# A change to a kernel

A Trainium2 kernel in Tile for eight cores. Each change is traced through the code before it is run; then its result is given, and at the end why.

## The inputs

From the reference program:

~~~python
kernel_name = 'mk_xattn_seq_d2_seqx_r4_cb2633'
~~~

The reference program's inputs, by name, type and shape, before any split over the cores:

~~~text
x: bfloat16 [32, 112, 512]
ctx_2048: bfloat16 [32, 375, 512]
mask_Bx1xSxS2_ff0: bfloat16 [32, 1, 112, 375]
L0_xattn_Wq: bfloat16 [512, 512]
L0_xattn_bq: bfloat16 [512]
L0_xattn_Wk: bfloat16 [512, 128]
L0_xattn_bk: bfloat16 [128]
L0_xattn_Wv: bfloat16 [512, 128]
L0_xattn_bv: bfloat16 [128]
L0_xattn_Wo: bfloat16 [512, 512]
L0_xattn_bo: bfloat16 [512]
L0_xattn_gamma: bfloat16 [512]
L0_xattn_beta: bfloat16 [512]
L1_xattn_Wq: bfloat16 [512, 512]
L1_xattn_bq: bfloat16 [512]
L1_xattn_Wk: bfloat16 [512, 128]
L1_xattn_bk: bfloat16 [128]
L1_xattn_Wv: bfloat16 [512, 128]
L1_xattn_bv: bfloat16 [128]
L1_xattn_Wo: bfloat16 [512, 512]
L1_xattn_bo: bfloat16 [512]
L1_xattn_gamma: bfloat16 [512]
L1_xattn_beta: bfloat16 [512]
~~~

## The kernel

This version passes the check below.

~~~python
from concourse import masks, mybir
B16 = mybir.dt.bfloat16
F32 = mybir.dt.float32
ALU = mybir.AluOpType
ACTF = mybir.ActivationFunctionType
ET = mybir.EngineType
NB, L, S, H = 4, 112, 375, 512
NC, SC = 3, 125
CSHIFT = 65.0
EPS = 1e-6
HL = L // 2
def input_shard_spec():
    return {
        "x": (("core_a", "core_b", "hbm"), None, None),
        "ctx_2048": (("core_a", "core_b", "hbm"), None, None),
        "mask_Bx1xSxS2_ff0": (("core_a", "core_b", "hbm"), None, None, None),
    }
def kernel(tc, ins, outs):
    nc = tc.nc
    out = outs[0]
    x_d, ctx_d, mask_d = ins["x"], ins["ctx_2048"], ins["mask_Bx1xSxS2_ff0"]
    W = [{k: ins[f"L{l}_xattn_{k}"] for k in ("Wq", "bq", "Wk", "bk", "Wv", "bv", "Wo", "bo", "gamma", "beta")}
         for l in range(2)]
    V, P, A, PE = nc.vector, nc.gpsimd, nc.scalar, nc.tensor
    with tc.sbuf_pool(name="res", bufs=1) as res, \
         tc.sbuf_pool(name="wk", bufs=2) as wk, \
         tc.sbuf_pool(name="pp", bufs=12) as ppool, \
         tc.psum_pool(name="ps_s", bufs=3) as ps_s, \
         tc.psum_pool(name="ps_m", bufs=2) as ps_m, \
         tc.manual_schedule(engines={ET.PE, ET.DVE, ET.Activation, ET.Pool}):
        ctx = [res.tile([128, NC, H], B16, name=f"ctx{b}") for b in range(NB)]
        xin = [res.tile([L, H], B16, name=f"xin{b}") for b in range(NB)]
        wq = [res.tile([128, 4, H], B16, name=f"wq{l}") for l in range(2)]
        wqp = [res.tile([128, 4, 4, 128], B16, name=f"wqp{l}") for l in range(2)]
        wkk = [res.tile([128, 4, 128], B16, name=f"wk{l}") for l in range(2)]
        wv = res.tile([128, 4, 2, 128], B16, name="wv")
        wo = [res.tile([128, 4, H], B16, name=f"wo{l}") for l in range(2)]
        brow = res.tile([10, 128], B16, name="brow")
        mrow = res.tile([NB, S], B16, name="mrow")
        vecs = {(k, l): res.tile([L, H], B16, name=f"{k}{l}b") for k in ("bo", "gamma", "beta") for l in range(2)}
        junk = res.tile([128, 512], B16, name="junk")
        def wview(a):
            return a[:, :].rearrange("(k p) n -> p k n", p=128)
        dq = nc.sync.dma_start
        cview = [ctx_d[b].rearrange("(c s) d -> s c d", s=SC) for b in range(NB)]
        dq(out=ctx[0][0:SC, 0, :], in_=cview[0][:, 0, :])
        A.dma_start(out=xin[0][:], in_=x_d[0])
        dq(out=wkk[0][:], in_=wview(W[0]["Wk"]))
        A.dma_start(out=wq[0][:], in_=wview(W[0]["Wq"]))
        for l in range(2):
            dq(out=brow[4 * l:4 * l + 4, :].rearrange("j (g d) -> j g d", d=16),
               in_=W[l]["bq"][:].rearrange("(g j d) -> j g d", j=4, d=16))
            dq(out=brow[8 + l:9 + l, :], in_=W[l]["bv"][:].unsqueeze(0))
        dq(out=mrow[:], in_=mask_d[:, 0, 0, :])
        dq(out=ctx[0][0:SC, 1:3, :], in_=cview[0][:, 1:3, :])
        for l in range(2):
            dq(out=wv[:, :, l, :], in_=wview(W[l]["Wv"]))
        dq(out=ctx[1][0:SC], in_=cview[1])
        dq(out=xin[1][:], in_=x_d[1])
        def load_wo(l):
            v = W[l]["Wo"][:, :].rearrange("(g j d) n -> g d j n", j=4, d=16)
            for g in range(8):
                dq(out=wo[l][16 * g:16 * g + 16, :, :], in_=v[g])
        load_wo(0)
        for k in ("bo", "gamma", "beta"):
            dq(out=vecs[k, 0][:], in_=W[0][k][:].partition_broadcast(L))
        for b in (2, 3):
            dq(out=ctx[b][0:SC], in_=cview[b])
            dq(out=xin[b][:], in_=x_d[b])
            if b == 2:
                dq(out=wkk[1][:], in_=wview(W[1]["Wk"]))
        dq(out=wq[1][:], in_=wview(W[1]["Wq"]))
        load_wo(1)
        for k in ("bo", "gamma", "beta"):
            dq(out=vecs[k, 1][:], in_=W[1][k][:].partition_broadcast(L))
        V.memset(junk[:], 0.0)
        A.preload_act_table(ACTF.Exp)
        ident = res.tile([128, 128], B16, name="ident")
        masks.make_identity(nc, ident[:])
        eo = res.tile([128, 2], F32, name="eo")
        ctxT = res.tile([128, 4, NB * NC, 128], B16, name="ctxT")
        K = res.tile([128, 2, NB, 2, NC, 128], B16, name="K")
        P.memset(ctxT[:, :, :, SC:128], 0.0)
        P.memset(K[:, :, :, :, :, SC:128].rearrange("p l b e c s -> p (l b e c) s"), 0.0)
        mhalf = res.tile([L, 1], F32, name="mhalf")
        P.memset(mhalf[:], -0.5)
        Vp = [res.tile([SC, NC, 2, 8, 32], B16, name=f"Vp{b}") for b in range(NB)]
        Q = [[res.tile([128, 4, L], B16, name=f"Q{l}{b}") for b in range(NB)] for l in range(2)]
        resid = [[res.tile([L, H], B16, name=f"r{l}{b}") for b in range(NB)] for l in range(2)]
        x1 = [res.tile([L, H], B16, name=f"x1{b}") for b in range(NB)]
        O = [[res.tile([128, 448], B16, name=f"O{l}{b}") for b in range(NB)] for l in range(2)]
        Rc = res.tile([128, 16, 2, 7], F32, name="Rc")
        bT = res.tile([128, 10], F32, name="bT")
        bvT = [res.tile([128, L], B16, name=f"bvT{l}") for l in range(2)]
        bobc = [res.tile([L, H], F32, name=f"bobc{l}") for l in range(2)]
        emb = res.tile([SC, NC, NB], B16, name="emb")
        emf = res.tile([SC, NC, NB], F32, name="emf")
        pieces = [(0, 0, L), (1, 0, L), (2, 0, L), (3, 0, HL), (3, HL, HL)]
        mine = [res.tile([n, H], B16, name=f"mine{i}") for i, (_, _, n) in enumerate(pieces)]
        every = [res.tile([n, 8, H], B16, name=f"every{i}") for i, (_, _, n) in enumerate(pieces)]
        wt = ps_m.tile([128, 448], F32, name="warm", tag="misc")
        for _ in range(5):
            PE.matmul(out=wt[:], lhsT=junk[:, 0:128], rhs=junk[:, 0:448], start=True, stop=True)
        idv = ident[:, :].rearrange("p (a e d) -> p a e d", e=2, d=16)
        for e in range(2):
            V.tensor_reduce(out=eo[:, e:e + 1], in_=idv[:, :, e, :], op=ALU.add, axis=mybir.AxisListType.XY)
        def mt(shape, dt, name):
            return ps_m.tile(shape, dt, name=name, tag="misc")
        def perm(l, j, eng):
            src = wq[l][:].rearrange("p k (g j d) -> p k g j d", j=4, d=16)[:, :, :, j, :]
            dst = wqp[l][:].rearrange("p k j (g d) -> p k j g d", d=16)[:, :, j, :, :]
            if eng is A:
                A.copy(out=dst, in_=src)
            else:
                eng.tensor_copy(out=dst, in_=src)
        def ctx_tr(m, b, c, i):
            for k in range(4):
                PE.transpose(out=m[:, i, k, 0:SC], in_=ctx[b][0:SC, c, 128 * k:128 * k + 128],
                             identity=ident[0:SC, 0:SC])
        def t_T(b, cs):
            m = mt([128, len(cs), 4, 128], B16, "mct")
            for i, c in enumerate(cs):
                ctx_tr(m, b, c, i)
            V.tensor_copy(out=ctxT[:, :, b * NC + cs[0]:b * NC + cs[-1] + 1, 0:SC].rearrange("p k c s -> p c k s"),
                          in_=m[:, :, :, 0:SC])
        def kmm(dst, l, b, c0, c1):
            for k in range(4):
                PE.matmul(out=dst, lhsT=wkk[l][:, k, :], rhs=ctxT[:, k, b * NC + c0:b * NC + c1, 0:SC],
                          start=(k == 0), stop=(k == 3))
        def t_K(l, b):
            m = mt([128, NC, SC], F32, "mk")
            kmm(m[:], l, b, 0, NC)
            ks = wk.tile([128, 1], F32, name="ks")
            kj = wk.tile([128, 75], F32, name="kj")
            V.tensor_scalar(out=kj[:], in0=m[:].rearrange("p c (a f) -> p (c a) f", f=5)[:, :, 2],
                            scalar1=1.0 / 75, scalar2=0.0, op0=ALU.mult, op1=ALU.add, accum_out=ks[:])
            kc = wk.tile([128, NC, SC], B16, name="kc")
            V.tensor_scalar(out=kc[:], in0=m[:], scalar1=ks[:], scalar2=None, op0=ALU.subtract)
            for e in range(2):
                V.tensor_scalar(out=K[:, l, b, e, :, 0:SC], in0=kc[:], scalar1=eo[:, e:e + 1], scalar2=None,
                                op0=ALU.mult)
        def t_V(b, cs):
            m = mt([128, len(cs), 2, 128], F32, "mv")
            for i, c in enumerate(cs):
                for k in range(4):
                    PE.matmul(out=m[:, i], lhsT=ctxT[:, k, b * NC + c, :], rhs=wv[:, k, :, :],
                              start=(k == 0), stop=(k == 3))
            for i, c in enumerate(cs):
                V.tensor_scalar(out=Vp[b][:, c, :, :, 0:16].rearrange("p l g d -> p (l g) d"),
                                in0=m[0:SC, i].rearrange("p l (g d) -> p (l g) d", d=16),
                                scalar1=emf[:, c, b:b + 1], scalar2=None, op0=ALU.mult)
        def em_fill(b):
            for c in range(NC):
                P.tensor_copy(out=Vp[b][:, c, :, :, 16:32].rearrange("p l g d -> p (l g) d"),
                              in_=emb[:, c, b:b + 1].unsqueeze(2).to_broadcast([SC, 16, 16]))
        def x_tr(m, src):
            for k in range(4):
                PE.transpose(out=m[:, k, :], in_=src[:, 128 * k:128 * k + 128], identity=ident[0:L, 0:L])
        xts = {}
        def t_xT(l, b):
            m = mt([128, 4, L], B16, "mxt")
            x_tr(m, xin[b] if l == 0 else x1[b])
            xt = wk.tile([128, 4, L], B16, name="xt")
            V.tensor_copy(out=xt[:], in_=m[:])
            xts[l, b] = xt
        def qmm(m, l, xt, j):
            for k in range(4):
                PE.matmul(out=m, lhsT=wqp[l][:, k, j, :], rhs=xt[:, k, :], start=(k == 0), stop=(k == 3))
        def qev(l, b, m, j0, j1):
            V.tensor_tensor(out=Q[l][b][:, j0:j1, :], in0=m,
                            in1=bT[:, 4 * l + j0:4 * l + j1].unsqueeze(2).to_broadcast([128, j1 - j0, L]),
                            op=ALU.add)
        def t_Q(l, b):
            xt = xts.pop((l, b))
            m = mt([128, 4, L], F32, "mq")
            for j in range(4):
                qmm(m[:, j, :], l, xt, j)
            qev(l, b, m[:], 0, 4)
        def t_BO(l):
            m = mt([L, H], F32, "mbo")
            for j in range(4):
                PE.matmul(out=m[:], lhsT=bvT[l][:], rhs=wo[l][:, j, :], start=(j == 0), stop=(j == 3))
            V.tensor_tensor(out=bobc[l][:], in0=m[:], in1=vecs["bo", l][:], op=ALU.add)
        def t_resid0(b):
            P.tensor_tensor(out=resid[0][b][:], in0=xin[b][:], in1=bobc[0][:], op=ALU.add)
        def t_OP(l, b, r0, n, dst, last=False):
            m = mt([n, H], F32, "mo")
            PE.matmul(out=m[:], lhsT=ident[0:L, r0:r0 + n], rhs=resid[l][b][:], start=True, stop=False)
            for j in range(4):
                if n == L:
                    lhsT = O[l][b][:, L * j:L * j + L]
                else:
                    o = 224 * (r0 // HL) + HL * j
                    lhsT = O[l][b][:, o:o + HL]
                PE.matmul(out=m[:], lhsT=lhsT, rhs=wo[l][:, j, :], start=False, stop=(j == 3))
            st = wk.tile([n, 6], F32, name="st")
            V.bn_stats(out=st[:], in_=m[:])
            mv = wk.tile([n, 2], F32, name="mvv")
            V.bn_aggr(out=mv[:], in_=st[:])
            rs = wk.tile([n, 1], F32, name="rs")
            P.tensor_scalar(out=rs[:], in0=mv[:, 1:2], scalar1=EPS, scalar2=None, op0=ALU.add)
            P.tensor_tensor(out=rs[:], in0=rs[:], in1=mhalf[0:n], op=ALU.pow)
            t = wk.tile([n, H], F32, name="t")
            V.scalar_tensor_tensor(out=t[:], in0=m[:], scalar=mv[:, 0:1], in1=vecs["gamma", l][0:n, :],
                                   op0=ALU.subtract, op1=ALU.mult)
            if last:
                V.scalar_tensor_tensor(out=dst[:], in0=t[:], scalar=rs[:, 0:1], in1=vecs["beta", l][0:n, :],
                                       op0=ALU.mult, op1=ALU.add)
            else:
                P.tensor_scalar(out=t[:], in0=t[:], scalar1=rs[:, 0:1], scalar2=None, op0=ALU.mult)
                P.tensor_tensor(out=dst[:], in0=t[:], in1=vecs["beta", l][0:n, :], op=ALU.add)
        def t_resid1(b):
            P.tensor_tensor(out=resid[1][b][:], in0=x1[b][:], in1=bobc[1][:], op=ALU.add)
        units = [(l, b, h, c) for l in range(2) for b in range(NB) for h in range(2) for c in range(NC)]
        NU = len(units)
        pt = {}
        def by_rows(l, b):
            return l == 1 and b == 3
        def scores(u):
            l, b, h, c = units[u]
            sa = [ps_s.tile([128, 2, 512], F32, name="sc", tag="sc") for _ in range(2)]
            for e in range(2):
                for r in range(4):
                    rows = slice(32 * r, 32 * r + 32)
                    if by_rows(l, b):
                        rhs = Q[l][b][rows, :, HL * h:HL * h + HL]
                    else:
                        rhs = Q[l][b][rows, 2 * h:2 * h + 2, :]
                    PE.matmul(out=sa[r // 2][:, r % 2, 224 * e:224 * e + 224], lhsT=K[rows, l, b, e, c, :], rhs=rhs,
                              start=True, stop=True, tile_position=(32 * r, 0), skip_group_check=True)
            return sa
        def exps(u, sa):
            pt[u] = []
            for i in range(2):
                p = ppool.tile([SC, 2, 448], B16, name="pt", tag="pt")
                A.activation(out=p[:], in_=sa[i][0:SC, :, 0:448], func=ACTF.Exp, bias=-CSHIFT, scale=0.25)
                pt[u].append(p)
        d1s = {}
        def av(g):
            l, b, h, _ = units[3 * g]
            t = mt([128, 448], F32, "nd")
            for c in range(NC):
                p = pt.pop(3 * g + c)
                for e in range(2):
                    for q in range(4):
                        PE.matmul(out=t[32 * q:32 * q + 32, 224 * e:224 * e + 224],
                                  lhsT=Vp[b][:, c, l, 2 * q + e, :], rhs=p[q // 2][:, q % 2, 224 * e:224 * e + 224],
                                  start=(c == 0 and e == 0), stop=(c == 2), tile_position=(0, 32 * q),
                                  skip_group_check=True)
            d1 = wk.tile([128, 2, 7, 32], F32, name="d1")
            V.transpose(out=d1[:].rearrange("p e m k -> p (e m k)"), in_=t[:])
            d1s[g] = d1
        def norm(g):
            l, b, h, _ = units[3 * g]
            d1 = d1s.pop(g)
            V.reciprocal(out=Rc[:, g], in_=d1[:, :, :, 16])
            ot = wk.tile([128, 7, 2, 16], B16, name="ot")
            V.tensor_tensor(out=ot[:].rearrange("p m e d -> p e m d"), in0=d1[:, :, :, 0:16],
                            in1=Rc[:, g].unsqueeze(3).to_broadcast([128, 2, 7, 16]), op=ALU.mult)
            V.transpose(out=O[l][b][:, 224 * h:224 * h + 224], in_=ot[:].rearrange("p m e d -> p (m e d)"))
        bg = {i: [] for i in range(NU + 1)}
        bg[0] += [(t_V, 0, (0, 1))]
        bg[1] += [(t_V, 0, (2,)), (t_T, 1, (0, 1))]
        bg[2] += [(t_T, 1, (2,)), (t_K, 0, 1), (em_fill, 1)]
        bg[3] += [(t_xT, 0, 1)]
        bg[4] += [(t_Q, 0, 1), (t_V, 1, (0, 1))]
        bg[5] += [(t_V, 1, (2,)), (t_BO, 0)] + [(t_resid0, b) for b in range(NB)]
        for b in (1, 2, 3):
            o, n = 6 * b, b + 1
            nl, nb = (0, n) if b < 3 else (1, 0)
            if b < 3:
                bg[o + 0] += [(t_T, n, (0, 1))]
                bg[o + 1] += [(t_T, n, (2,)), (t_K, nl, nb)]
                bg[o + 2] += [(em_fill, n), (t_xT, nl, nb), (t_OP, 0, b - 1, 0, L, x1[b - 1])]
                bg[o + 3] += [(t_Q, nl, nb)]
                bg[o + 4] += [(t_V, n, (0, 1)), (t_V, n, (2,))]
            else:
                bg[o + 1] += [(t_K, nl, nb)]
                bg[o + 2] += [(t_xT, nl, nb), (t_OP, 0, b - 1, 0, L, x1[b - 1])]
                bg[o + 3] += [(t_Q, nl, nb)]
                bg[o + 5] += [(t_BO, 1)]
        for j in range(4):
            bg[13 + j] += [(perm, 1, j, P)]
        for b in range(NB):
            o = 24 + 6 * b
            bg[o + 4] += [(t_resid1, b)]
            if b < 3:
                bg[o + 1] += [(t_K, 1, b + 1)]
                bg[o + 2] += [(t_xT, 1, b + 1)]
                bg[o + 3] += [(t_Q, 1, b + 1)]
            if b == 0:
                bg[o + 2] += [(t_OP, 0, 3, 0, L, x1[3])]
            else:
                bg[o + 2] += [(t_OP, 1, b - 1, 0, L, mine[b - 1])]
        bg[47] += [(t_OP, 1, 3, 0, HL, mine[3], True)]
        sends = {24 + 6 * (i + 1) + 4: i for i in range(3)}
        def warm(n):
            for _ in range(n):
                PE.matmul(out=wt[:], lhsT=junk[:, 0:128], rhs=junk[:, 0:448], start=True, stop=True)
        pm = ps_s.tile([128, 2, 4, 256], B16, name="p0", tag="sc")
        pk = ps_s.tile([128, 2, 512], F32, name="p1", tag="sc")
        px = ps_s.tile([128, 2, 4, 256], B16, name="p2", tag="sc")
        ctx_tr(pm, 0, 0, 0)
        A.copy(out=ctxT[:, :, 0, 0:SC], in_=pm[:, 0, :, 0:SC])
        for k in range(4):
            PE.transpose(out=px[:, 0, k, 0:L], in_=xin[0][:, 128 * k:128 * k + 128], identity=ident[0:L, 0:L])
        xt0 = wk.tile([128, 4, L], B16, name="xt")
        V.tensor_copy(out=xt0[:], in_=px[:, 0, :, 0:L])
        kmm(pk[:, 0, 0:SC], 0, 0, 0, 1)
        ks0 = wk.tile([128, 1], F32, name="ks")
        kj0 = wk.tile([128, 75], F32, name="kj")
        V.tensor_scalar(out=kj0[:, 0:25], in0=pk[:, 0, 0:SC].rearrange("p (a f) -> p a f", f=5)[:, :, 2],
                        scalar1=1.0 / 25, scalar2=0.0, op0=ALU.mult, op1=ALU.add, accum_out=ks0[:])
        def kev0(c, src):
            for e in range(2):
                V.tensor_scalar(out=K[:, 0, 0, e, c, 0:SC], in0=src, scalar1=ks0[:], scalar2=eo[:, e:e + 1],
                                op0=ALU.subtract, op1=ALU.mult)
        kev0(0, pk[:, 0, 0:SC])
        warm(4)
        mb = mt([128, 10], B16, "mb")
        PE.transpose(out=mb[:], in_=brow[:], identity=ident[0:10, 0:10])
        mm = mt([SC, NC, 4], B16, "mm")
        for c in range(NC):
            PE.transpose(out=mm[:, c, :], in_=mrow[:, SC * c:SC * c + SC], identity=ident[0:4, 0:4])
        perm(0, 0, V)
        perm(0, 1, A)
        V.tensor_copy(out=bT[:], in_=mb[:])
        A.activation(out=emb[:], in_=mm[:], func=ACTF.Exp)
        pq = ps_s.tile([128, 2, 512], F32, name="p3", tag="sc")
        for j in range(2):
            qmm(pq[:, 0, L * j:L * j + L], 0, xt0, j)
        qev(0, 0, pq[:, 0, 0:2 * L].rearrange("p (j l) -> p j l", l=L), 0, 2)
        mc1 = mt([128, 1, 4, 128], B16, "mct")
        ctx_tr(mc1, 0, 1, 0)
        A.copy(out=ctxT[:, :, 1, 0:SC], in_=mc1[:, 0, :, 0:SC])
        mc2 = mt([128, 1, 4, 128], B16, "mct")
        ctx_tr(mc2, 0, 2, 0)
        V.tensor_copy(out=ctxT[:, :, 2, 0:SC], in_=mc2[:, 0, :, 0:SC])
        sa = scores(0)
        exps(0, sa)
        mk1 = mt([128, SC], F32, "mk1")
        kmm(mk1[:], 0, 0, 1, 2)
        mk2 = mt([128, SC], F32, "mk2")
        kmm(mk2[:], 0, 0, 2, 3)
        kev0(1, mk1[:])
        V.tensor_copy(out=emf[:], in_=emb[:])
        em_fill(0)
        perm(0, 2, P)
        perm(0, 3, P)
        kev0(2, mk2[:])
        def t_Q0b():
            m = mt([128, 2, L], F32, "mq0")
            for j in range(2):
                qmm(m[:, j, :], 0, xt0, 2 + j)
            qev(0, 0, m[:], 2, 4)
            for l in range(2):
                P.tensor_copy(out=bvT[l][:], in_=bT[:, 8 + l:9 + l].to_broadcast([128, L]))
        bg[0] = bg[0] + [(t_Q0b,)]
        groups = [list(range(8))]
        with tc.collective(replica_groups=groups, shared_outs=[e[:] for e in every], sems=5) as cc:
            sems = cc.sems
            def send(i):
                cc.remote_dma_broadcast_einops(every[i][:], mine[i][:], remote_sem=sems[i],
                                               repeat="R p f -> S p R f")
            for u in range(NU):
                nxt = scores(u + 1) if u + 1 < NU else None
                if u > 0:
                    exps(u, sa)
                sa = nxt
                if u % 3 == 0 and u > 0:
                    av(u // 3 - 1)
                for t in bg[u]:
                    t[0](*t[1:])
                if u % 3 == 0 and u > 0:
                    norm(u // 3 - 1)
                if u in sends:
                    send(sends[u])
            send(3)
            av(NU // 3 - 1)
            norm(NU // 3 - 1)
            t_OP(1, 3, HL, HL, mine[4], True)
            send(4)
            for i in range(5):
                cc.wait_inc(sems[i], 16, acquire=[every[i][:]])
        ov = out.rearrange("(r b) l d -> b l r d", b=NB)
        for i, (b, r0, n) in enumerate(pieces):
            dq(out=ov[b][r0:r0 + n], in_=every[i][:])
~~~

## The check

Each version is built for the chip and then run in the instruction-level simulator with its race detector on. The run must end, and the outputs must be finite and agree with the reference within bounds. A version can fail by a data race, a semaphore race, a deadlock, NaN or inf, wrong values, a read of memory that it has not written, or a refusal by the build. The simulator fills memory that was never written with NaN and refuses most reads of bytes that still belong to an earlier tile. Tile gives a tile its slot at its first write; tiles of one tag take their slots in the order in which the code first writes them, while other ready work may be reordered; a deadlock over slots is found when the kernel is built.

## Change 1, to the kernel above

~~~diff
--- before.py
+++ after.py
@@ -104,6 +104,13 @@
         idv = ident[:, :].rearrange("p (a e d) -> p a e d", e=2, d=16)
         for e in range(2):
             V.tensor_reduce(out=eo[:, e:e + 1], in_=idv[:, :, e, :], op=ALU.add, axis=mybir.AxisListType.XY)
+        lowq = []
+        def pop():
+            if lowq:
+                lowq.pop(0)()
+        def flush():
+            while lowq:
+                pop()
         def mt(shape, dt, name):
             return ps_m.tile(shape, dt, name=name, tag="misc")
         def perm(l, j, eng):
@@ -123,6 +130,7 @@
                 ctx_tr(m, b, c, i)
             V.tensor_copy(out=ctxT[:, :, b * NC + cs[0]:b * NC + cs[-1] + 1, 0:SC].rearrange("p k c s -> p c k s"),
                           in_=m[:, :, :, 0:SC])
+            pop()
         def kmm(dst, l, b, c0, c1):
             for k in range(4):
                 PE.matmul(out=dst, lhsT=wkk[l][:, k, :], rhs=ctxT[:, k, b * NC + c0:b * NC + c1, 0:SC],
@@ -134,21 +142,23 @@
             kj = wk.tile([128, 75], F32, name="kj")
             V.tensor_scalar(out=kj[:], in0=m[:].rearrange("p c (a f) -> p (c a) f", f=5)[:, :, 2],
                             scalar1=1.0 / 75, scalar2=0.0, op0=ALU.mult, op1=ALU.add, accum_out=ks[:])
+            pop()
             kc = wk.tile([128, NC, SC], B16, name="kc")
             V.tensor_scalar(out=kc[:], in0=m[:], scalar1=ks[:], scalar2=None, op0=ALU.subtract)
-            for e in range(2):
-                V.tensor_scalar(out=K[:, l, b, e, :, 0:SC], in0=kc[:], scalar1=eo[:, e:e + 1], scalar2=None,
-                                op0=ALU.mult)
-        def t_V(b, cs):
-            m = mt([128, len(cs), 2, 128], F32, "mv")
-            for i, c in enumerate(cs):
+            pop()
+            for e, eng in ((0, V), (1, P)):
+                eng.tensor_scalar(out=K[:, l, b, e, :, 0:SC], in0=kc[:], scalar1=eo[:, e:e + 1], scalar2=None,
+                                  op0=ALU.mult)
+        def t_V(b, l):
+            m = mt([128, NC, 128], F32, "mv")
+            for c in range(NC):
                 for k in range(4):
-                    PE.matmul(out=m[:, i], lhsT=ctxT[:, k, b * NC + c, :], rhs=wv[:, k, :, :],
+                    PE.matmul(out=m[:, c], lhsT=ctxT[:, k, b * NC + c, :], rhs=wv[:, k, l, :],
                               start=(k == 0), stop=(k == 3))
-            for i, c in enumerate(cs):
-                V.tensor_scalar(out=Vp[b][:, c, :, :, 0:16].rearrange("p l g d -> p (l g) d"),
-                                in0=m[0:SC, i].rearrange("p l (g d) -> p (l g) d", d=16),
+            for c in range(NC):
+                V.tensor_scalar(out=Vp[b][:, c, l, :, 0:16], in0=m[0:SC, c].rearrange("p (g d) -> p g d", d=16),
                                 scalar1=emf[:, c, b:b + 1], scalar2=None, op0=ALU.mult)
+                pop()
         def em_fill(b):
             for c in range(NC):
                 P.tensor_copy(out=Vp[b][:, c, :, :, 16:32].rearrange("p l g d -> p (l g) d"),
@@ -162,6 +172,7 @@
             x_tr(m, xin[b] if l == 0 else x1[b])
             xt = wk.tile([128, 4, L], B16, name="xt")
             V.tensor_copy(out=xt[:], in_=m[:])
+            pop()
             xts[l, b] = xt
         def qmm(m, l, xt, j):
             for k in range(4):
@@ -176,6 +187,7 @@
             for j in range(4):
                 qmm(m[:, j, :], l, xt, j)
             qev(l, b, m[:], 0, 4)
+            pop()
         def t_BO(l):
             m = mt([L, H], F32, "mbo")
             for j in range(4):
@@ -184,6 +196,7 @@
         def t_resid0(b):
             P.tensor_tensor(out=resid[0][b][:], in0=xin[b][:], in1=bobc[0][:], op=ALU.add)
         def t_OP(l, b, r0, n, dst, last=False):
+            flush()
             m = mt([n, H], F32, "mo")
             PE.matmul(out=m[:], lhsT=ident[0:L, r0:r0 + n], rhs=resid[l][b][:], start=True, stop=False)
             for j in range(4):
@@ -196,19 +209,24 @@
             st = wk.tile([n, 6], F32, name="st")
             V.bn_stats(out=st[:], in_=m[:])
             mv = wk.tile([n, 2], F32, name="mvv")
-            V.bn_aggr(out=mv[:], in_=st[:])
             rs = wk.tile([n, 1], F32, name="rs")
-            P.tensor_scalar(out=rs[:], in0=mv[:, 1:2], scalar1=EPS, scalar2=None, op0=ALU.add)
-            P.tensor_tensor(out=rs[:], in0=rs[:], in1=mhalf[0:n], op=ALU.pow)
             t = wk.tile([n, H], F32, name="t")
-            V.scalar_tensor_tensor(out=t[:], in0=m[:], scalar=mv[:, 0:1], in1=vecs["gamma", l][0:n, :],
-                                   op0=ALU.subtract, op1=ALU.mult)
+            def ln1():
+                V.bn_aggr(out=mv[:], in_=st[:])
+                P.tensor_scalar(out=rs[:], in0=mv[:, 1:2], scalar1=EPS, scalar2=None, op0=ALU.add)
+                P.tensor_tensor(out=rs[:], in0=rs[:], in1=mhalf[0:n], op=ALU.pow)
+            def ln2():
+                V.scalar_tensor_tensor(out=t[:], in0=m[:], scalar=mv[:, 0:1], in1=vecs["gamma", l][0:n, :],
+                                       op0=ALU.subtract, op1=ALU.mult)
+                if last:
+                    V.scalar_tensor_tensor(out=dst[:], in0=t[:], scalar=rs[:, 0:1], in1=vecs["beta", l][0:n, :],
+                                           op0=ALU.mult, op1=ALU.add)
+                else:
+                    P.tensor_scalar(out=t[:], in0=t[:], scalar1=rs[:, 0:1], scalar2=None, op0=ALU.mult)
+                    P.tensor_tensor(out=dst[:], in0=t[:], in1=vecs["beta", l][0:n, :], op=ALU.add)
+            lowq.extend([ln1, ln2])
             if last:
-                V.scalar_tensor_tensor(out=dst[:], in0=t[:], scalar=rs[:, 0:1], in1=vecs["beta", l][0:n, :],
-                                       op0=ALU.mult, op1=ALU.add)
-            else:
-                P.tensor_scalar(out=t[:], in0=t[:], scalar1=rs[:, 0:1], scalar2=None, op0=ALU.mult)
-                P.tensor_tensor(out=dst[:], in0=t[:], in1=vecs["beta", l][0:n, :], op=ALU.add)
+                flush()
         def t_resid1(b):
             P.tensor_tensor(out=resid[1][b][:], in0=x1[b][:], in1=bobc[1][:], op=ALU.add)
         units = [(l, b, h, c) for l in range(2) for b in range(NB) for h in range(2) for c in range(NC)]
@@ -253,45 +271,39 @@
         def norm(g):
             l, b, h, _ = units[3 * g]
             d1 = d1s.pop(g)
-            V.reciprocal(out=Rc[:, g], in_=d1[:, :, :, 16])
             ot = wk.tile([128, 7, 2, 16], B16, name="ot")
-            V.tensor_tensor(out=ot[:].rearrange("p m e d -> p e m d"), in0=d1[:, :, :, 0:16],
-                            in1=Rc[:, g].unsqueeze(3).to_broadcast([128, 2, 7, 16]), op=ALU.mult)
-            V.transpose(out=O[l][b][:, 224 * h:224 * h + 224], in_=ot[:].rearrange("p m e d -> p (m e d)"))
+            lowq.extend([
+                lambda: V.reciprocal(out=Rc[:, g], in_=d1[:, :, :, 16]),
+                lambda: V.tensor_tensor(out=ot[:].rearrange("p m e d -> p e m d"), in0=d1[:, :, :, 0:16],
+                                        in1=Rc[:, g].unsqueeze(3).to_broadcast([128, 2, 7, 16]), op=ALU.mult),
+                lambda: V.transpose(out=O[l][b][:, 224 * h:224 * h + 224],
+                                    in_=ot[:].rearrange("p m e d -> p (m e d)")),
+            ])
         bg = {i: [] for i in range(NU + 1)}
-        bg[0] += [(t_V, 0, (0, 1))]
-        bg[1] += [(t_V, 0, (2,)), (t_T, 1, (0, 1))]
-        bg[2] += [(t_T, 1, (2,)), (t_K, 0, 1), (em_fill, 1)]
-        bg[3] += [(t_xT, 0, 1)]
-        bg[4] += [(t_Q, 0, 1), (t_V, 1, (0, 1))]
-        bg[5] += [(t_V, 1, (2,)), (t_BO, 0)] + [(t_resid0, b) for b in range(NB)]
-        for b in (1, 2, 3):
-            o, n = 6 * b, b + 1
-            nl, nb = (0, n) if b < 3 else (1, 0)
-            if b < 3:
-                bg[o + 0] += [(t_T, n, (0, 1))]
-                bg[o + 1] += [(t_T, n, (2,)), (t_K, nl, nb)]
-                bg[o + 2] += [(em_fill, n), (t_xT, nl, nb), (t_OP, 0, b - 1, 0, L, x1[b - 1])]
+        bg[0] += [(t_V, 0, 0)]
+        bg[1] += [(t_T, 1, (0, 1))]
+        bg[2] += [(em_fill, 1), (t_T, 1, (2,))]
+        bg[3] += [(t_K, 0, 1), (t_xT, 0, 1)]
+        bg[4] += [(t_Q, 0, 1), (t_V, 1, 0)]
+        bg[5] += [(t_BO, 0)] + [(t_resid0, b) for b in range(NB)]
+        for b in range(1, 8):
+            o, l = 6 * b, b // 4
+            nl, nb = (b + 1) // 4, (b + 1) % 4
+            pl, pb = (b - 1) // 4, (b - 1) % 4
+            bg[o + 1] += [(t_OP, pl, pb, 0, L, x1[pb] if pl == 0 else mine[pb])]
+            if b < 7:
+                if nl == 0:
+                    bg[o] += [(t_T, nb, (0, 1))]
+                    bg[o + 1] = [(t_T, nb, (2,))] + bg[o + 1]
+                    bg[o + 2] += [(em_fill, nb)]
+                bg[o + 2] += [(t_K, nl, nb), (t_xT, nl, nb)]
                 bg[o + 3] += [(t_Q, nl, nb)]
-                bg[o + 4] += [(t_V, n, (0, 1)), (t_V, n, (2,))]
-            else:
-                bg[o + 1] += [(t_K, nl, nb)]
-                bg[o + 2] += [(t_xT, nl, nb), (t_OP, 0, b - 1, 0, L, x1[b - 1])]
-                bg[o + 3] += [(t_Q, nl, nb)]
-                bg[o + 5] += [(t_BO, 1)]
+                bg[o + 4] += [(t_V, nb, nl)]
+            if l == 1:
+                bg[o + 5] += [(t_resid1, b - 4)]
+        bg[18] = [(t_BO, 1)] + bg[18]
         for j in range(4):
             bg[13 + j] += [(perm, 1, j, P)]
-        for b in range(NB):
-            o = 24 + 6 * b
-            bg[o + 4] += [(t_resid1, b)]
-            if b < 3:
-                bg[o + 1] += [(t_K, 1, b + 1)]
-                bg[o + 2] += [(t_xT, 1, b + 1)]
-                bg[o + 3] += [(t_Q, 1, b + 1)]
-            if b == 0:
-                bg[o + 2] += [(t_OP, 0, 3, 0, L, x1[3])]
-            else:
-                bg[o + 2] += [(t_OP, 1, b - 1, 0, L, mine[b - 1])]
         bg[47] += [(t_OP, 1, 3, 0, HL, mine[3], True)]
         sends = {24 + 6 * (i + 1) + 4: i for i in range(3)}
         def warm(n):
@@ -355,7 +367,7 @@
             qev(0, 0, m[:], 2, 4)
             for l in range(2):
                 P.tensor_copy(out=bvT[l][:], in_=bT[:, 8 + l:9 + l].to_broadcast([128, L]))
-        bg[0] = bg[0] + [(t_Q0b,)]
+        bg[0] = [(t_Q0b,)] + bg[0]
         groups = [list(range(8))]
         with tc.collective(replica_groups=groups, shared_outs=[e[:] for e in every], sems=5) as cc:
             sems = cc.sems
@@ -369,10 +381,9 @@
                 sa = nxt
                 if u % 3 == 0 and u > 0:
                     av(u // 3 - 1)
+                    norm(u // 3 - 1)
                 for t in bg[u]:
                     t[0](*t[1:])
-                if u % 3 == 0 and u > 0:
-                    norm(u // 3 - 1)
                 if u in sends:
                     send(sends[u])
             send(3)
~~~

### Trace

1. The hunks in order.
 - `lowq`, `pop`, `flush`: a Python list of deferred closures. They touch no memory until called.
 - `t_T`: one `pop()` after the eviction.
 - `t_K`: two pops; the `K[..., e=1]` write moves from V to P.
 - `t_V(b, l)`: one layer per call, PSUM tile `[128, NC, 128]` F32 under tag `misc`, rhs `wv[:, k, l, :]`, one pop per chunk.
 - `t_xT`, `t_Q`: one pop each.
 - `t_OP`: `flush()` at entry; `bn_aggr` and everything after it goes into `ln1`, `ln2`; a flush at the end only if `last`.
 - `norm`: three deferred closures over `Rc`, `d1`, `ot`, `O`.
 - `bg`: a new schedule.
 - `t_Q0b` moves to the front of `bg[0]`; `norm` moves to just after `av`.

2. `t_V` shapes. `m` is 3·128·4 = 1536 bytes, inside one 2 KiB bank. Chunk c's four matmuls finish before chunk c+1's `start`, so clearing the bank's bits cuts no open sum. The Trainium skill's PSUM page says such a clear leaves the data in place. The eviction reads `m[0:SC, c]` as `p g d`, 8×16, into `Vp[b][:, c, l, :, 0:16]`, also 8×16. The shapes agree.

3. Is each V half written before `av` reads it? Layer 0: `t_V(0,0)` at u=0, `(1,0)` at 4, `(2,0)` at 10, `(3,0)` at 16. Layer 1, from `bg[o + 4] += [(t_V, nb, nl)]` with b=3..6: u=22, 28, 34, 40. The first readers are `av(0)` at u=3, `av(2)` at 9, `av(4)` at 15, `av(6)` at 21, `av(8)` at 27, `av(10)` at 33, `av(12)` at 39 and `av(14)` at 45. `em_fill` fills both layers at u=2, 8, 14, and before the loop for batch 0. All writes come first.

4. K on Pool: `eng.tensor_scalar(out=K[:, l, b, e, :, 0:SC], in0=kc[:], scalar1=eo[:, e:e + 1], ...)` has SBUF operands only; `kc` and `eo` are SBUF tiles, so the ban on Pool touching PSUM is not met. `t_K(0,1)` at u=3 and `t_Q(0,1)` at u=4 precede `scores(6)`, issued at u=5. For later batches o+2 and o+3 precede o+5. Tile generates the cross-engine semaphores.

5. Can `O` be read by `t_OP` before its deferred transpose? For b=1: `av(1)` and `norm(1)` run at u=6, and `t_OP(0,0)` at u=7 begins with `flush()`. For b=7: group 13 is queued at u=42 and flushed at u=43. At the end `norm(15)` precedes `t_OP(1,3,HL,...)`, whose entry flush drains it. The question closes on that entry flush.

6. Could holding `m` until `ln2` jam the two `misc` slots? After `t_OP` at u=7, `t_K(0,2)` at u=8 takes the other slot, and its two pops issue `ln1` and `ln2` before `t_xT` asks for a tile. The same holds at 13/14, 19/20, 25/26, 31/32 and 37/38. After u=43 only `nd` of `av(14)` at u=45 comes, into the other slot; then `t_OP` at u=47 flushes before its own `mo`. No cycle over slots is seen. `d1`, with two slots, is released likewise: group 13's reads are issued at u=43 and group 14's at u=47, before `d1` of group 15 needs a third place.

7. `x1` readers. `t_OP(0,pb)` runs at u=7, 13, 19, 25 and its `ln2` is popped one unit later. `t_xT(1,·)` runs at u=20, 26, 32, 38. At u=20 `t_K(1,0)` stands before `t_xT(1,0)`, which reads `x1[0]`, long written. `t_resid1` at 29, 35, 41, 47 follows the writes, and `t_BO(1)` at u=18 gives `bobc[1]`. `t_OP(1,·)` at 31, 37, 43 and 47 finds its `resid[1]`; in `bg[47]` `t_resid1` is listed before `t_OP`. These order correctly.

8. Are `mine[0..2]` written before they are sent? `sends = {24 + 6 * (i + 1) + 4: i ...}` gives {34: 0, 40: 1, 46: 2}. `send(i)` reads `mine[i][:]` through `remote_dma_broadcast_einops`. The writer is the last line of `ln2`: `P.tensor_tensor(out=dst[:], ...)`.
 - i=0: `t_OP(1,0)` at u=31 queues [ln1, ln2]. `t_K(1,2)` at u=32 pops both. The send at 34 comes after.
 - i=1: `t_OP(1,1)` at u=37, `t_K(1,3)` at u=38 pops both, send at 40. Also ordered.
 - i=2: `t_OP(1,2)` at u=43 (b=7, o=42) queues [ln1, ln2], and `last` is False, so no end flush.

9. Following i=2 further. For b=7 the guard `if b < 7:` removes `t_K`, `t_xT`, `t_Q` and `t_V`. So `bg[44]`, `bg[45]` and `bg[46]` are empty, and `bg[43]` holds only that `t_OP`. At u=45 `av(14)` pops nothing and `norm(14)` appends three closures, giving [ln1, ln2, recip, mult, transpose]. Neither `scores` nor `exps` pops. At u=46 `if u in sends: send(sends[u])` calls `send(2)` with `ln2` still in the list. The next drain is the entry `flush()` of `t_OP(1,3,0,HL,...)` in `bg[47]`.

10. Does any dependency repair this? Tile records dependencies as instructions are created. When the send is created, no instruction has written `mine[2]`: it is a `res` tile whose only writer is the `ln2` of this call. The later write at u=47 can at most be ordered after the send's read. Nothing else writes those bytes: `pieces[2]` owns `mine[2]` alone. So the broadcast reads memory never written, on every schedule. Had the bytes gone through unchecked, NaN would reach `every[2]` and the output, a later symptom of the same fault.

11. Remaining places. `t_Q0b` ahead of `t_V(0,0)` needs only `xt0`, `wqp[0]` and `bT`, issued earlier. `mine[3]` and `mine[4]` use `last=True`, so the end flush writes them before `send(3)` and `send(4)`.

12. Weighing. One fault is found and it is certain: `send(2)` at u=46 precedes the only write of `mine[2]`, issued at u=47. How the builder treats a tile first used by a read is not shown; the printed rule about unwritten memory describes it best. The forecast is failure by a read of memory that was never written.

Verdict before the run: it reads memory that it has not written, or goes out of bounds (chance of passing: 3 in 100).

### Result

The version read memory that it had not written, or went out of bounds.

~~~text
concourse.bass_interp.WorkerFailure: Worker process crashed during simulation: 4 (exit code 1)
Worker 4 raised RuntimeError: Attempt to read data for sbuf tensor mine2_235 (id: 79) accessed memory that's uninitialized
~~~

## Trying a fix

Step 9 already found this fault, and steps 8 and 10 give its setting. The message's `mine2_235` on worker 4 is `mine[2]`, which `send(2)` reads at u=46 while its only writer, `ln2`, is still queued. A repair must issue the queue before the broadcast; inside `send` this covers all five sends.

~~~diff
--- before.py
+++ after.py
@@ -373,4 +373,5 @@
             sems = cc.sems
             def send(i):
+                flush()
                 cc.remote_dma_broadcast_einops(every[i][:], mine[i][:], remote_sem=sems[i],
                                                repeat="R p f -> S p R f")
~~~

At u=46 the flush issues `ln1`, `ln2` and group 14's three closures, so Tile orders the send after the write of `mine[2]`. The `d1` of group 14 is already written by then, and `mo` is released before u=47. At the other four sends the queue is empty, so nothing there moves. What remains is a fault that the crash hid, perhaps a wrong value; the trace's other orders hold when recounted. Chance of passing: 92 in 100.

The patched version passed the check.

The pass confirms that draining `lowq` inside `send` cures the fault: the write of `mine[2]` now precedes the broadcast (not run on a chip). At u=46 it also issues group 14's three closures, which gives up one unit of their deferral. Recounted, the other four sends find an empty list, so the line moves nothing there. Popping the two entries in `bg[44]` would be another place to mend.

## Why change 1 failed

The deciding rule, that no version may read memory it has not written, comes from the check. In the earlier passing kernel `t_OP` wrote `dst` inline, at u=44 for `mine[2]`, two units ahead of the send.

A chip would be harmed too (not run): the broadcast's source would hold leftover SBUF bytes, and nothing sends `mine[2]` again, so batch 2's output rows would be wrong.

The trace in hindsight. Step 9 decided it: empty `bg[44]` to `bg[46]`, a list of five closures at u=46, and the send before the next flush. Steps 8 and 10 also hold: the first two sends have a `t_K` that pops both closures, and the sole write of `mine[2]` came at u=47. The result settles step 12's doubt about a tile first used by a read: the program built and the simulator objected. The pass of the patched version supports, in the simulator, the closings on slots, `O`, `x1`, Pool's share of `K` and the split `t_V`, whose lines it keeps; the added flush alters when the list drains only at u=46.

To carry over. When work is deferred into a list that other tasks drain, find for each consumer outside that list, here each `send`, the pop that issues its producer first, and run the last trips, where guards remove the tasks that pop.
